# A change to a kernel

A Trainium2 kernel in raw Bass. Each change is traced through the code before it is run; then its result is given, and at the end why.

## The inputs

From the reference program:

~~~python
kernel_name = 'mk_prb_d1_jaxref_r8_114a4e'
~~~

The reference program's inputs, by name, type and shape:

~~~text
L0_attn_x: float32 [4, 512, 256]
L0_attn_wq: float32 [256, 2048]
L0_attn_w_down: float32 [256, 128]
L0_attn_w_up: float32 [128, 4096]
L0_attn_wo: float32 [2048, 256]
L0_ffn_gate_w: float32 [8, 256]
L0_ffn_w1: float32 [8, 256, 176]
L0_ffn_w2: float32 [8, 176, 256]
L0_ffn_w3: float32 [8, 256, 176]
L0_ffn_sw1: float32 [256, 176]
L0_ffn_sw2: float32 [176, 256]
L0_ffn_sw3: float32 [256, 176]
~~~

## The kernel

This version passes the check below. Parts that the changes do not touch are left out, as marked.

~~~python
from contextlib import ExitStack
import concourse.bass as bass
import numpy as np
from concourse import mybir
B, T, D = 4, 512, 256
H, DH, DL = 16, 128, 128
E, HID, TOP_K = 8, 176, 2
ROUTED_SCALE = 2.5
ROPE_BASE = 10000.0
EPS = 1e-5
SCALE = DH ** -0.5
P = 128
KD = D // P
NT = T // P
TT = B * NT
PAIRS = H // 2
HIDDEN = (E + 1) * HID
HTILES = -(-HIDDEN // P)
FPAIRS = -(-HTILES // 2)
SLOTS = H * B
LEAD = 4
CPARTS = 3
GX = DL + E
BIG = 1e30
DX = D + 2
GROUPS = TT // 2
RTILES = (TOP_K * B * T + E * (P - 1)) // P
STILES = TT
FTILES = STILES + RTILES
F_AT = -3
GAPS = (STILES - 3, STILES - 2)
F_LAST = F_AT + FTILES - 1 + len(GAPS)
UP = 2 * HID
W13, W2C = KD * UP, 2 * D
FCOLS = W13 + W2C
PART = [slice(0, W13), slice(W13, FCOLS)]
# ... lines 37 to 40 left out
I32 = mybir.dt.int32
ALU = mybir.AluOpType
ACT = mybir.ActivationFunctionType
AX = mybir.AxisListType
WQ, WK, WUV, WO = 0, 512, 768, 1024
ATTN_COLS = 1536
W1, W3, W2 = 0, 512, 1024
FFN_COLS = 1536
PT_AT = [0, 512, 896, 1152]
PR_AT = [0, 128, 384, 768]
PROBS = 1280
def cuts(start, count, every):
    edges = [start] + [n for n in range(start + 1, start + count) if n % every == 0] + [start + count]
    return list(zip(edges, edges[1:]))
def moe_attention_kernel(nc, x_d, attn_d, ffn_d, wdown_d, gate_d, cos_d, sin_d, mask_d, ident_d,
                         iota_d, sel_d, out_d):
    with ExitStack() as ctx:
        def sb(name, shape, dt=F32):
            return ctx.enter_context(nc.sbuf_tensor(name, shape, dt))
        def ps(name, shape):
            return ctx.enter_context(nc.psum_tensor(name, shape, F32))
        def sem(name):
            return ctx.enter_context(nc.semaphore(name))
        xs_d = nc.dram_tensor("xs_sorted", (RTILES * P, DX), F32).ap()
        ys_d = nc.dram_tensor("ys_tokens", (1 + P + TT * P, D), F32).ap()
        ws_d = nc.dram_tensor("expert_parts", (E, P, 2 * FCOLS), F32).ap()
# ... lines 67 to 79 left out
        raw_f = sb("raw_f", [P, FCOLS])
# ... lines 81 to 85 left out
        wt = sb("wt", [P, 2, FCOLS], F32R)
# ... lines 87 to 110 left out
        rstd = sb("rstd", [P, 3, TT])
# ... lines 112 to 122 left out
        before = sb("before", [P, P], BF16)
# ... lines 124 to 129 left out
        share = sb("share", [P, 4])
        s_bank = [ps(f"scores{i}", [P, T]) for i in range(2)]
        pt_bank = ps("probs_t", [P, T])
        u_bank = ps("u_acc", [P, T])
        qk_bank = ps("qk_proj", [P, T])
        f_bank = ps("ffn", [P, T])
        out_bank = [ps(f"out_acc{i}", [P, 2, D]) for i in range(2)]
        ld_x, ld_const = [sem(f"ld_x{b}") for b in range(B)], sem("ld_const")
        ld_table, ld_a = sem("ld_table"), sem("ld_a")
        ld_raw, st_part = sem("ld_raw"), [sem(f"st_part{n}") for n in range(3)]
        ld_xs, st_y = [sem(f"ld_xs{i}") for i in range(2)], [sem(f"st_y{i}") for i in range(2)]
        ld_w13, ld_w2 = sem("ld_w13"), sem("ld_w2")
        st_zsum = sem("st_zsum")
        st_zero, st_rows, ld_rows = sem("st_zero"), sem("st_rows"), [sem(f"ld_rows{g}") for g in range(GROUPS)]
        st_out = sem("st_out")
        stats, var_ok, std_ok = sem("stats"), sem("var_ok"), sem("std_ok")
        inv_step = sem("inv_step")
        xn_ok, xt_ok, xhi_ok, xlo_ok = sem("xn_ok"), sem("xt_ok"), sem("xhi_ok"), sem("xlo_ok")
        wd_hi_ok, wd_lo_ok = sem("wd_hi_ok"), sem("wd_lo_ok")
        ct_ok, cthi_ok, ctlo_ok = sem("ct_ok"), sem("cthi_ok"), sem("ctlo_ok")
        c_ok, clo_ok = sem("c_ok"), sem("clo_ok")
        tanh_ok = sem("tanh_ok")
        route_step, chosen_ok, rank_ok, rcopy_ok, place_ok = (sem("route_step"), sem("chosen_ok"), sem("rank_ok"),
                                                              sem("rcopy_ok"), sem("place_ok"))
        const_ok, zero_ok = sem("const_ok"), sem("zero_ok")
        ids_ok, ids2_ok, home_ok = sem("ids_ok"), sem("ids2_ok"), sem("home_ok")
# ... lines 156 to 159 left out
        sh_hi_ok, sh_lo_ok = sem("sh_hi_ok"), sem("sh_lo_ok")
# ... lines 161 to 171 left out
        N_CONST, N_TABLE = 4, 3
# ... lines 173 to 185 left out
        def f32(ap):
            return ap.bitcast(F32)
        def need(eng, semaphore, value):
            if value > 0:
                eng.wait_ge(semaphore, value)
        def flat(ap):
            return ap.rearrange("p t e -> p (t e)")
        def exists(m):
            return 0 <= m < SLOTS
        def where(m):
            return (m // 8) % 2, (m % 8) // 2, m % 2
        def prep(s):
            q, r = s // 8 + 1, s % 8
            return (q, r) if s >= 0 and q < PAIRS else (None, None)
        def ffn_tile(s):
            return s - F_AT - sum(g < s for g in GAPS) if F_AT <= s <= F_LAST and s not in GAPS else None
        def routed(f):
            return f - STILES if f is not None and f >= STILES else None
        def pro_batch(s):
            return s + LEAD + 1 if 0 <= s + LEAD + 1 < B else None
        PICK_AT, PLACE_AT = 0, 2
        RAW_DMAS = [0]
        for e in (E, *range(E)):
            RAW_DMAS.append(RAW_DMAS[-1] + 2 * len(cuts(e * HID, HID, 2 * P)))
            RAW_DMAS.append(RAW_DMAS[-1] + sum(len(cuts(e * HID + n, m, P)) for n, m in ((0, P), (P, HID - P))))
        RAW_DMAS = RAW_DMAS[2:]
        def part_steps(s):
            return (s + 3,) if 0 <= s + 3 < 2 * E else ()
        SCATTERS = {PLACE_AT + 1 + n: 3 + (n % 5 == 4) for n in range(10)}
        def scatter_steps(s):
            n = sum(m for at, m in SCATTERS.items() if at < s)
            return range(n, n + SCATTERS.get(s, 0))
        BACK = {F_LAST + 3: (4, 5), F_LAST + 4: (6, 7), F_LAST + 5: (0, 1), F_LAST + 6: (2, 3)}
        ADDS = {57: (4,), 58: (5,), 59: (6,), 60: (7, 0), 61: (1,), 62: (2,), 63: (3,)}
        ADD_ORDER = [g for at in sorted(ADDS) for g in ADDS[at]]
        def last_head(g, s):
            return max(m for m in range(s - 1) if where(m)[1] == g // 2)
        def groups_added(b):
            return 1 + max(ADD_ORDER.index(g) for g in (2 * b, 2 * b + 1))
        def moves_rows(s):
            return s in SCATTERS
        def late(m):
            return m > F_LAST + 1
        def turn_bank(m, j):
            return f_bank if late(m) and j % 2 else pt_bank
        def back_steps(s):
            return BACK.get(s, ())
        block = ctx.enter_context(nc.Block())
        @block.sync
        def _(sp):
            def expert_up(e):
                up = raw_f[:, 0:W13].rearrange("p (k w n) -> p k w n", k=KD, w=2)
                for a, z in cuts(e * HID, HID, 2 * P):
                    for w, base in enumerate((W1, W3)):
                        src = ffn_d[a // (2 * P)][:, base:base + 2 * D].rearrange("p (k n) -> p k n", k=KD)
                        at = a % (2 * P)
                        sp.dma_start(up[:, :, w, a - e * HID:z - e * HID],
                                     src[:, :, at:at + z - a]).then_inc(ld_raw, 16)
            def expert_down(e):
                for c in range(2):
                    first, rows = e * HID + c * P, min(P, HID - c * P)
                    for a, z in cuts(first, rows, P):
                        src = ffn_d[a // (2 * P)][a % P:a % P + z - a, W2 + a // P % 2 * D:W2 + a // P % 2 * D + D]
                        sp.dma_start(raw_f[a - first:z - first, W13 + c * D:W13 + c * D + D], src).then_inc(ld_raw, 16)
            for b in range(B):
                sp.dma_start(acc[:, NT * b:NT * b + NT, :],
                             x_d[b].rearrange("(i p) d -> p i d", p=P)).then_inc(ld_x[b], 16)
# ... lines 253 to 264 left out
            def zero_rows(n):
                third = RTILES // 3
                sp.dma_start(xs_d.rearrange("(t p) d -> p t d", p=P)[:, n * third:(n + 1) * third, :],
                             zeros.unsqueeze(1).to_broadcast([P, third, DX])).then_inc(st_zero, 16)
            def zero_sums():
                sp.dma_start(ys_d[1:].rearrange("(t p) d -> p t d", p=P),
                             mask[:, 0:D].unsqueeze(1).to_broadcast([P, 1 + TT, D])).then_inc(st_zsum, 16)
            def attn_weights(q):
                sp.wait_ge(wa_hi_ok, q)
                sp.wait_ge(wa_lo_ok, q)
                sp.wait_ge(m_ok, q)
                sp.dma_start(raw_a[:, :], attn_d[q]).then_inc(ld_a, 16)
            def expert_step(n):
                if n > 0:
                    to = ws_d[(n - 1) // 2].rearrange("p (a c) -> p a c", a=2)
                    c = PART[(n - 1) % 2]
                    sp.wait_ge(part_hi_ok, n)
                    sp.dma_start(to[:, 0, c], f32(split[:, 0:c.stop - c.start])).then_inc(st_part[0], 16)
                    sp.wait_ge(part_lo_ok, n)
                    sp.dma_start(to[:, 1, c], raw_f[:, c]).then_inc(st_part[(n - 1) % 2 + 1], 16)
                if n < 2 * E:
                    if n == 0:
                        sp.wait_ge(sh_hi_ok, 1)
                        sp.wait_ge(sh_lo_ok, 1)
                    if n >= 2:
                        sp.wait_ge(st_part[n % 2 + 1], 16 * (n // 2))
                    (expert_up, expert_down)[n % 2](n // 2)
            def rows_in(t):
                if t >= RTILES:
                    return
                if t == 0:
                    sp.wait_ge(st_rows, 16 * TOP_K * TT)
                if t >= 2:
                    sp.wait_ge(fx_ok, t - 1)
                    sp.wait_ge(home_ok, t - 1)
                sp.dma_start(xs[:, t % 2, :], xs_d[t * P:(t + 1) * P, :]).then_inc(ld_xs[t % 2], 16)
            owner_reg = [None]
            def weights_in(t, part):
# ... lines 303 to 316 left out
                c = slice(0, W13) if part == 0 else slice(W13, FCOLS)
                sp.dma_start(f32(wt[:, :, c]), src[:, :, c]).then_inc((ld_w13, ld_w2)[part], 16)
            def results_in(g):
                if g == ADD_ORDER[0]:
                    for i in range(2):
                        sp.wait_ge(st_y[i], 16 * len(range(i, RTILES, 2)))
                sp.dma_start(xn[:, 2 * g:2 * g + 2, 0:D],
                             ys_d[1 + P:][2 * g * P:2 * (g + 1) * P].rearrange("(i p) d -> p i d",
                                                                               p=P)).then_inc(ld_rows[g], 16)
# ... lines 326 to 361 left out
        def _(pe):
            def product(out, pairs, start, stop, **kw):
                n = 0
                for (a_hi, a_lo), (b_hi, b_lo) in pairs:
                    for a, b in ((a_hi, b_hi), (a_hi, b_lo), (a_lo, b_hi)):
                        last = pe.matmul(out, a, b, start=start and n == 0,
                                         stop=stop and n == 3 * len(pairs) - 1, **kw)
                        n += 1
                return last
            def value_output(bank):
                for hp in range(2):
                    last = pe.matmul(bank[:, hp * D:hp * D + D], raw_a[:, WUV + hp * DL:WUV + hp * DL + DL],
                                     raw_a[:, WO + hp * D:WO + hp * D + D], start=True, stop=True)
                last.then_inc(m_ok, 1)
            def x_rows(b, k, bank):
                for i in range(NT):
                    pe.wait_ge(xn_ok, NT * b + i + 1)
                    last = pe.transpose(bank[:, i * P:i * P + P], xn[:, NT * b + i, k * P:k * P + P], ident[:, :])
                last.then_inc(xt_ok, 1)
            def x_of(b):
                return [(xn_hi[:, k, b * T:b * T + T], xn_lo[:, k, b * T:b * T + T]) for k in range(KD)]
            def latent(b, bank):
                pe.wait_ge(xlo_ok, KD * (b + 1))
                product(bank, [((wd_hi[:, k, 0:DL], wd_lo[:, k, 0:DL]), x_of(b)[k]) for k in range(KD)],
                        True, True).then_inc(ct_ok, 1)
            def latent_rows(b):
                for i in range(NT):
                    x = [(hi[:, i * P:i * P + P], lo[:, i * P:i * P + P]) for hi, lo in x_of(b)]
                    last = product(three[:, i, :] if i < 3 else rows_bank[:, 0:GX],
                                   [(x[k], (wd_hi[:, k, :], wd_lo[:, k, :])) for k in range(KD)], True, True)
                last.then_inc(c_ok, 1)
            def ranks():
                pe.wait_ge(chosen_ok, 1)
                pe.wait_ge(add_ok, 2)
                pe.matmul(rank_bank[:, 0:TT * E], before[:, :], chosen[:, :], start=True, stop=True)
                pe.matmul(rank_bank[:, TT * E:2 * TT * E], ones[:, :], chosen[:, :], start=True,
                          stop=True).then_inc(rank_ok, 1)
# ... lines 399 to 493 left out
            def bank_free(f):
                if f <= STILES:
                    need(pe, ysh_ok, f)
                else:
                    pe.wait_ge(yev_ok, f - STILES)
            def sorted_rows(f):
                t = routed(f)
                if t is None:
                    return
                bank_free(f)
                pe.wait_ge(ld_xs[t % 2], 16 * (t // 2 + 1))
                for k in range(KD):
                    last = pe.transpose(f_bank[:, k * P:k * P + P], xs[:, t % 2, k * P:k * P + P], ident[:, :])
                last.then_inc(fx_ok, 1)
            def hidden(f):
# ... lines 509 to 511 left out
                if t is None:
                    bank_free(f)
                    if f == 0:
                        pe.wait_ge(m_lo_ok, 1)
                        pe.wait_ge(sh_hi_ok, 1)
                        pe.wait_ge(sh_lo_ok, 1)
                    x = [(xn_hi[:, k, f * P:f * P + P], xn_lo[:, k, f * P:f * P + P]) for k in range(KD)]
                else:
# ... lines 520 to 524 left out
            def hidden_rows(f):
                if f is None:
                    return
                pe.wait_ge(g_ok, f + 1)
                for c in range(2):
                    last = pe.transpose(f_bank[:, c * P:c * P + P], g[:, c * P:c * P + P], ident[:, :])
                last.then_inc(gt_ok, 1)
            def expert_output(f):
                if f is None:
                    return
                t = routed(f)
                pe.wait_ge(glo_ok, f + 1)
                if t is not None:
                    pe.wait_ge(ld_w2, 16 * (t + 1))
                w = [(wt[:, 0, W13 + c * D:W13 + c * D + D], wt[:, 1, W13 + c * D:W13 + c * D + D]) for c in range(2)]
                x = [(g_hi[:, c * P:c * P + P], g_lo[:, c * P:c * P + P]) for c in range(2)]
                product(f_bank[:, 0:D], list(zip(x, w)), True, True).then_inc(y_ok, 1)
            def batch_rows(s):
                b = pro_batch(s)
                if b is None:
                    return
                pe.wait_ge(clo_ok, b)
                pe.wait_ge(tanh_ok, b)
                x_rows(b, 0, u_bank)
                x_rows(b, 1, pt_bank)
            def batch_latents(s):
                b = pro_batch(s)
                if b is None:
                    return
                pe.wait_ge(ctlo_ok, b)
                latent(b, latent_bank)
                latent_rows(b)
# ... lines 557 to 594 left out
        def _(ac):
            def m_parts(p_count, parity, bank):
                ac.wait_ge(m_ok, p_count)
                ac.activation(m_hi[:, parity, :], bank, ACT.Copy).then_inc(m_hi_ok, 1)
            def x_high(b, k, bank):
                ac.wait_ge(xt_ok, KD * b + k + 1)
                ac.activation(xn_hi[:, k, b * T:b * T + T], bank[:, :], ACT.Copy).then_inc(xhi_ok, 1)
            def latent(b, bank):
                ac.wait_ge(ct_ok, b + 1)
                ac.activation(ct_hi[:, b * T:b * T + T], bank, ACT.Copy).then_inc(cthi_ok, 1)
            def latent_rows(b):
                ac.wait_ge(c_ok, b + 1)
                t = NT * b + 3
                ac.activation(c_hi[:, NT * b:t, :], three[:, :, 0:DL], ACT.Copy)
                ac.activation(c_hi[:, t, :], rows_bank[:, 0:DL], ACT.Copy)
                ac.activation(score[:, NT * b:t, :], three[:, :, DL:GX], ACT.Tanh, scale=0.5)
                ac.activation(score[:, t, :], rows_bank[:, DL:GX], ACT.Tanh, scale=0.5).then_inc(tanh_ok, 1)
            def std_of(b):
                t = slice(NT * b, NT * b + NT)
                ac.wait_ge(var_ok, b + 1)
                ac.activation(std[:, t], rstd[:, 0, t], ACT.Sqrt).then_inc(std_ok, 1)
            std_of(0)
            ac.wait_ge(ld_const, 16 * N_CONST)
            ac.activation(wd_hi[:, :, 0:DL], wd_r, ACT.Copy).then_inc(wd_hi_ok, 1)
            ac.activation(wd_hi[:, :, DL:GX], gate_r[:, :, :], ACT.Copy).then_inc(wd_hi_ok, 1)
            for k in range(KD):
                x_high(0, k, s_bank[k])
            std_of(1)
            ac.wait_ge(ld_a, 16)
            ac.activation(wa_hi[:, 0, :], raw_a[:, 0:WUV], ACT.Copy).then_inc(wa_hi_ok, 1)
            m_parts(1, 0, f_bank[:, :])
            ac.wait_ge(zero_ok, 2)
            ac.activation(std[:, 2 * NT:TT], g[:, 0:2 * NT], ACT.Tanh)
            def batch_latents(b):
                if b is None:
                    return
                latent(b, latent_bank)
                latent_rows(b)
            def shared_parts():
                ac.wait_ge(ld_raw, 16 * RAW_DMAS[0])
                for c in PART:
                    last = ac.activation(wt[:, 0, c], raw_f[:, c], ACT.Copy)
                last.then_inc(sh_hi_ok, 1)
            def expert_parts(n):
                ac.wait_ge(ld_raw, 16 * RAW_DMAS[n + 1])
                need(ac, st_part[0], 16 * n)
                c = PART[n % 2]
                ac.activation(split[:, 0:c.stop - c.start], raw_f[:, c], ACT.Copy).then_inc(part_hi_ok, 1)
            def swap(m, which):
                if not exists(m):
                    return
                ac.wait_ge(proj_ok, 2 * m + which + 1)
                need(ac, rot_ok[which], m)
                for half in range(2):
                    last = ac.activation(swapped[64 * half:64 * half + 64, which, :],
                                         qk_bank[64 - 64 * half:128 - 64 * half, :], ACT.Copy)
                last.then_inc(swap_ok, 1)
            def rot_parts(m, which):
                if not exists(m):
                    return
                ac.wait_ge(rot_ok[which], m + 1)
                need(ac, score_ok, 4 * (m - 1))
                ac.activation(qk_hi[:, m % 2, which, :], rot[:, which, :], ACT.Copy).then_inc(rhi_ok[which], 1)
            def exps(m, i):
                if not exists(m):
# ... lines 660 to 669 left out
            def pt_parts(m, j):
                if not exists(m):
                    return
                if m > 0:
                    ac.wait_ge(w_ok, 4 * (m - 1) + j + 1)
                ac.wait_ge(pt_ok, 4 * m + j + 1)
                n = T - j * P
                ac.activation(pt_hi[:, PT_AT[j]:PT_AT[j] + n], turn_bank(m, j)[:, 0:n], ACT.Copy).then_inc(pthi_ok, 1)
            def u_parts(m):
                if not exists(m):
                    return
                need(ac, d_ok, 2 * m)
                ac.wait_ge(w_ok, 4 * (m + 1))
                ac.activation(u_hi[:, :], u_bank[:, :], ACT.Copy).then_inc(uhi_ok, 1)
            def sorted_parts(f):
                t = routed(f)
                if t is None:
                    return
                need(ac, hu_ok, f)
                ac.wait_ge(fx_ok, t + 1)
                ac.activation(xs_hi[:, :], f_bank[:, 0:D], ACT.Copy).then_inc(xshi_ok, 1)
            def tanh(f):
                if f is None:
                    return
                need(ac, gated_ok, f)
                ac.wait_ge(hu_ok, f + 1)
                ac.activation(th[:, :], f_bank[:, 0:HID], ACT.Tanh, scale=0.5).then_inc(th_ok, 1)
            def g_parts(f):
                if f is None:
                    return
                need(ac, y_ok, f)
                ac.wait_ge(gt_ok, f + 1)
                ac.activation(g_hi[:, :], f_bank[:, 0:2 * P], ACT.Copy).then_inc(ghi_ok, 1)
            def result(f):
                t = routed(f)
                if t is None:
                    return
                need(ac, st_y[t % 2], 16 * (t // 2))
                ac.wait_ge(y_ok, f + 1)
                ac.wait_ge(home_ok, t + 1)
                ac.activation(ysb[:, t % 2, :], f_bank[:, 0:D], ACT.Copy,
                              scale=share[:, t % 4:t % 4 + 1]).then_inc(yev_ok, 1)
            def weights(s):
                q, r = prep(s)
                if r == 2:
                    need(ac, proj_ok, 16 * (q - 1))
                    ac.wait_ge(ld_a, 16 * (q + 1))
                    ac.activation(wa_hi[:, q % 2, :], raw_a[:, 0:WUV], ACT.Copy).then_inc(wa_hi_ok, 1)
                if r == 3:
                    need(ac, d_ok, 16 * (q - 1))
                    m_parts(q + 1, q % 2, out_bank[0][:, :, :].rearrange("p n d -> p (n d)"))
            for s in range(-LEAD, SLOTS):
# ... lines 722 to 738 left out
                g_parts(f)
                rot_parts(s + 3, 1)
                pt_parts(s + 1, 1)
                for n in part_steps(s):
                    expert_parts(n)
                if s == -LEAD:
                    latent(b1, latent_bank)
                swap(s + 4, 0)
                if s == -LEAD:
                    shared_parts()
                    latent_rows(b1)
                if b is not None:
                    x_high(b, 0, u_bank)
                    x_high(b, 1, pt_bank)
        @block.gpsimd
        def _(pool):
            pool.memset(raw_f[:, W13 + D:FCOLS], 0.0).then_inc(zero_ok, 1)
            pool.memset(g[:, :], 0.0).then_inc(zero_ok, 1)
            pool.memset(u_lo[:, 0:DX].bitcast(U32), 0).then_inc(zero_ok, 1)
            pool.memset(scan[:, :, 0:TT + 1, :], 0.0).then_inc(const_ok, 1)
            pool.memset(tiles_of[:, :, 0:E], 0.0).then_inc(const_ok, 1)
            pool.memset(ones[:, :], 1.0).then_inc(const_ok, 1)
            pool.wait_ge(ld_const, 16 * N_CONST)
            pool.tensor_scalar(iota_e[:, :], iota[:, :], 1.0, -float(E), ALU.mult, ALU.add).then_inc(const_ok, 1)
            for n in range(2):
                pool.tensor_scalar(steps_r[:, n, :], iota[:, :], float(P), float(n * E * P), ALU.mult,
                                   ALU.add).then_inc(const_ok, 1)
            for n in range(5):
                pool.tensor_scalar(steps_t[:, n, :], iota[:, :], 1.0, float(n * E), ALU.mult,
                                   ALU.add).then_inc(const_ok, 1)
            def weights_low(q):
                pool.wait_ge(wa_hi_ok, q + 1)
                pool.tensor_tensor(wa_lo[:, q % 2, :], raw_a[:, 0:WUV], f32(wa_hi[:, q % 2, :]),
                                   ALU.subtract).then_inc(wa_lo_ok, 1)
            weights_low(0)
            pool.wait_ge(ld_table, 16 * N_TABLE)
            def shared_parts():
                pool.wait_ge(sh_hi_ok, 1)
                for c in PART:
                    last = pool.tensor_tensor(wt[:, 1, c], raw_f[:, c], f32(wt[:, 0, c]), ALU.subtract)
                last.then_inc(sh_lo_ok, 1)
            def sin_product(m, which):
                if not exists(m):
                    return
                pool.wait_ge(swap_ok, 2 * m + which + 1)
                if which == 1:
                    pool.wait_ge(rot_ok[0], m + 1)
                pool.tensor_tensor(swapped[:, which, :], swapped[:, which, :], sin_t[:, :],
                                   ALU.mult).then_inc(sinm_ok[which], 1)
            def rotate(m, which):
                if not exists(m):
                    return
                pool.wait_ge(cosm_ok[which], m + 1)
                pool.wait_ge(sinm_ok[which], m + 1)
                pool.tensor_tensor(rot[:, which, :], rot[:, which, :], swapped[:, which, :],
                                   ALU.add).then_inc(rot_ok[which], 1)
            def rot_parts(m, which):
                if not exists(m):
                    return
                pool.wait_ge(rhi_ok[which], m + 1)
                pool.tensor_tensor(qk_lo[:, m % 2, which, :], rot[:, which, :], f32(qk_hi[:, m % 2, which, :]),
                                   ALU.subtract).then_inc(rlo_ok[which], 1)
            def scatter(n):
                k, t = divmod(n, TT)
# ... lines 803 to 813 left out
            def result_home(f):
# ... lines 815 to 822 left out
                pool.indirect_dma_start(out=ys_d,
                                        out_offset=bass.IndirectOffsetOnAxis(ap=home[:, t % 4:t % 4 + 1], axis=0),
                                        in_=ysb[:, t % 2, :], in_offset=None,
                                        compute_op=ALU.add).then_inc(st_y[t % 2], 16)
            def row_homes(f):
                t = routed(f)
                if t is None:
                    return
                pool.wait_ge(ld_xs[t % 2], 16 * (t // 2 + 1))
                need(pool, st_y[t % 2], 16 * (t // 2 - 1))
                pool.tensor_copy(share[:, t % 4:t % 4 + 1], xs[:, t % 2, D + 1:DX])
                pool.tensor_scalar(home[:, t % 4:t % 4 + 1], xs[:, t % 2, D:D + 1], first_id[:, 0:1], None,
                                   ALU.max).then_inc(home_ok, 1)
            def add_routed(group, s):
                pool.wait_ge(ld_rows[group], 16)
                pool.wait_ge(add_ok, NT * (last_head(group, s) + 1))
                a = acc[:, 2 * group:2 * group + 2, :]
                pool.tensor_tensor(a, a, xn[:, 2 * group:2 * group + 2, 0:D], ALU.add).then_inc(yadd_ok, 1)
            for s in range(-LEAD, SLOTS):
                q, r = prep(s)
# ... lines 843 to 846 left out
                    for n in scatter_steps(s)[:2]:
                        scatter(n)
                else:
                    rotate(s + 3, 1)
                rot_parts(s + 3, 0)
                rot_parts(s + 3, 1)
                sin_product(s + 4, 0)
                if s == -LEAD:
                    shared_parts()
                if r == 2:
                    weights_low(q)
                for n in scatter_steps(s)[2:]:
                    scatter(n)
                result_home(ffn_tile(s - 1))
                row_homes(ffn_tile(s + 1))
                for group in ADDS.get(s, ()):
                    add_routed(group, s)
                if s == -LEAD + 1:
                    pool.tensor_scalar(before[:, :], mask[:, T - P:T], -1.0, None, ALU.is_lt).then_inc(const_ok, 1)
        @block.vector
        def _(ve):
            steps = {"route": 0, "inv": 0, "adds": 0, "shared": 0}
            def step(ins):
                steps["route"] += 1
                ins.then_inc(route_step, 1)
                ve.wait_ge(route_step, steps["route"])
            def variance(b):
                ve.wait_ge(ld_x[b], 16)
                need(ve, inv_step, b)
                for i in range(NT):
                    last = ve.bn_stats(bn[:, i, :], acc[:, NT * b + i, :])
                last.then_inc(stats, 1)
                ve.wait_ge(stats, b + 1)
                for i in range(NT):
                    last = ve.bn_aggr(mv[:, NT * b + i, :], bn[:, i, :])
                last.then_inc(inv_step, 1)
            def newton(v, r, m, out):
                step(ve.tensor_tensor(m, r, r, ALU.mult))
                step(ve.scalar_tensor_tensor(out=m, in0=m, scalar=-0.5, in1=v, op0=ALU.mult, op1=ALU.mult))
                step(ve.scalar_tensor_tensor(out=out, in0=m, scalar=1.5, in1=r, op0=ALU.add, op1=ALU.mult))
            def guarded(b):
                ve.wait_ge(inv_step, b + 1)
                t = slice(NT * b, NT * b + NT)
                ve.tensor_scalar(rstd[:, 0, t], mv[:, t, 1], EPS, None, ALU.add).then_inc(var_ok, 1)
            def inverse_std(b):
                v, r, m = (rstd[:, k, NT * b:NT * b + NT] for k in range(3))
                ve.wait_ge(std_ok, b + 1)
                step(ve.reciprocal(r, std[:, NT * b:NT * b + NT]))
                newton(v, r, m, v)
            def inverse_std_late():
                t = slice(2 * NT, TT)
                v, r, m = (rstd[:, k, t] for k in range(3))
                ve.wait_ge(inv_step, B)
                step(ve.tensor_scalar(v, mv[:, t, 1], EPS, None, ALU.add))
                step(ve.tensor_scalar(r.bitcast(I32), v.bitcast(I32), -0.5, 1597463007.0, ALU.mult, ALU.add))
                newton(v, r, m, r)
                newton(v, r, m, r)
                newton(v, r, m, v)
            def normalised(b):
                for t in range(NT * b, NT * b + NT):
                    ve.tensor_scalar(xn[:, t, 0:D], acc[:, t, :], mv[:, t, 0:1],
                                     rstd[:, 0, t:t + 1], ALU.subtract, ALU.mult).then_inc(xn_ok, 1)
            def x_low(b, k, bank):
                ve.wait_ge(xhi_ok, KD * b + k + 1)
                ve.tensor_tensor(xn_lo[:, k, b * T:b * T + T], bank[:, :],
                                 f32(xn_hi[:, k, b * T:b * T + T]), ALU.subtract).then_inc(xlo_ok, 1)
            def latent_low(b, bank):
                ve.wait_ge(cthi_ok, b + 1)
                ve.tensor_tensor(ct_lo[:, b * T:b * T + T], bank,
                                 f32(ct_hi[:, b * T:b * T + T]), ALU.subtract).then_inc(ctlo_ok, 1)
            def latent_rows(b):
                ve.wait_ge(tanh_ok, b + 1)
                t = NT * b + 3
                ve.tensor_tensor(c_lo[:, NT * b:t, :], three[:, :, 0:DL], f32(c_hi[:, NT * b:t, :]), ALU.subtract)
                ve.tensor_tensor(c_lo[:, t, :], rows_bank[:, 0:DL], f32(c_hi[:, t, :]),
                                 ALU.subtract).then_inc(clo_ok, 1)
            def m_parts(p_count, parity, bank):
                ve.wait_ge(m_hi_ok, p_count)
                ve.tensor_tensor(m_lo[:, parity, :], bank, f32(m_hi[:, parity, :]),
                                 ALU.subtract).then_inc(m_lo_ok, 1)
            variance(0)
            guarded(0)
            inverse_std(0)
            normalised(0)
            ve.wait_ge(wd_hi_ok, 2)
            ve.tensor_tensor(wd_lo[:, :, 0:DL], wd_r, f32(wd_hi[:, :, 0:DL]), ALU.subtract).then_inc(wd_lo_ok, 1)
            ve.tensor_tensor(wd_lo[:, :, DL:GX], gate_r[:, :, :], f32(wd_hi[:, :, DL:GX]),
                             ALU.subtract).then_inc(wd_lo_ok, 1)
            variance(1)
            guarded(1)
            for k in range(KD):
                x_low(0, k, s_bank[k])
            m_parts(1, 0, f_bank[:, :])
            inverse_std(1)
            normalised(1)
            variance(2)
            variance(3)
            def batch_latents(b):
                if b is None:
                    return
                latent_low(b, latent_bank)
                latent_rows(b)
            ve.wait_ge(ld_table, 16 * N_TABLE)
            def row_ids():
                below = route_m[:, 0:P]
                ve.wait_ge(const_ok, 3 + 1 + 2 + 5)
                step(ve.tensor_scalar(below, mask[:, T - P:T], -1.0, None, ALU.is_ge))
                step(ve.tensor_reduce(first_id[:, :], below, AX.X, ALU.add))
                ve.tensor_scalar(xn[:, :, D], steps_r[:, :, :].rearrange("p n e -> p (n e)"), first_id[:, 0:1],
                                 float(P), ALU.add, ALU.add).then_inc(ids_ok, 1)
            all_t = [P, TT, E]
            numbers = iota_e[:, :].unsqueeze(1).to_broadcast(all_t)
            def route_scores():
                ve.wait_ge(tanh_ok, B)
                ve.wait_ge(const_ok, 3 + 1 + 2 + 5)
                step(ve.tensor_scalar(score[:, :, :], score[:, :, :], 0.5, 0.5, ALU.mult, ALU.add))
            def route_best(k):
                of = (score, work)[k]
                step(ve.tensor_reduce(best[:, k, :], of[:, :, :], AX.X, ALU.max))
                step(ve.tensor_tensor(pick[:, k, :, :], of[:, :, :],
                                      best[:, k, :].unsqueeze(2).to_broadcast(all_t), ALU.is_equal))
                step(ve.tensor_tensor(pick[:, k, :, :], pick[:, k, :, :], numbers, ALU.mult))
            def route_pick(k):
                step(ve.tensor_reduce(best_e[:, :], pick[:, k, :, :], AX.X, ALU.min))
                step(ve.tensor_tensor(pick[:, k, :, :], numbers, best_e[:, :].unsqueeze(2).to_broadcast(all_t),
                                      ALU.is_equal))
                if k == 0:
                    step(ve.scalar_tensor_tensor(out=work[:, :, :], in0=pick[:, 0, :, :], scalar=-4.0,
                                                 in1=score[:, :, :], op0=ALU.mult, op1=ALU.add))
                else:
                    ve.tensor_tensor(chosen[:, :].rearrange("p (t e) -> p t e", e=E), pick[:, 0, :, :],
                                     pick[:, 1, :, :], ALU.add).then_inc(chosen_ok, 1)
            def route_weights():
                step(ve.tensor_tensor(tsum[:, 0, :], best[:, 0, :], best[:, 1, :], ALU.add))
                step(ve.tensor_scalar(tsum[:, 0, :], tsum[:, 0, :], 1e-20, None, ALU.add))
                step(ve.reciprocal(tsum[:, 1, :], tsum[:, 0, :]))
                for k, to in enumerate((xn[:, :, D + 1], topw[:, :])):
                    last = ve.scalar_tensor_tensor(out=to, in0=best[:, k, :], scalar=0.5 * ROUTED_SCALE,
                                                   in1=tsum[:, 1, :], op0=ALU.mult, op1=ALU.mult)
                last.then_inc(weights_ok, 1)
            def copy_ranks():
                ve.wait_ge(rank_ok, 1)
                ve.tensor_copy(ranks_of, rank_bank[:, 0:2 * TT * E]).then_inc(rcopy_ok, 1)
# ... lines 990 to 992 left out
            def place_counts():
                ve.wait_ge(rcopy_ok, 1)
                step(ve.tensor_copy(scan[:, 0, TT + 1:2 * TT, :], count[:, 0:TT - 1, :]))
                for n, d in enumerate((1, 2, 4, 8)):
                    step(ve.tensor_tensor(scan[:, (n + 1) % 2, TT:2 * TT, :], scan[:, n % 2, TT:2 * TT, :],
                                          scan[:, n % 2, TT - d:2 * TT - d, :], ALU.add))
            def place_tiles():
                step(ve.tensor_tensor(best_e[:, 0:E], scan[:, 0, 2 * TT - 1, :], count[:, TT - 1, :], ALU.add))
                ve.tensor_tensor(score[:, :, :], scan[:, 0, TT:2 * TT, :], rank, ALU.add)
                step(ve.tensor_tensor(work[:, :, :], best_e[:, 0:E].unsqueeze(1).to_broadcast(all_t),
                                      flat(steps_r[:, :, :]).unsqueeze(2).to_broadcast(all_t), ALU.is_gt))
                step(ve.tensor_reduce(tiles_of[:, 0, E:2 * E], work[:, :, :].rearrange("p t e -> p e t"), AX.X, ALU.add))
            def place_starts():
                for to, of, d in ((1, 0, 1), (2, 1, 2), (1, 2, 4)):
                    step(ve.tensor_tensor(tiles_of[:, to, E:2 * E], tiles_of[:, of, E:2 * E],
                                          tiles_of[:, of, E - d:2 * E - d], ALU.add))
                step(ve.tensor_tensor(tiles_of[:, 2, E:2 * E], ends, tiles_of[:, 0, E:2 * E], ALU.subtract))
                step(ve.scalar_tensor_tensor(out=work[:, :, :],
                                             in0=tiles_of[:, 2, E:2 * E].unsqueeze(1).to_broadcast(all_t),
                                             scalar=float(P), in1=score[:, :, :], op0=ALU.mult, op1=ALU.add))
            def place_rows():
                for k in range(TOP_K):
                    last = ve.tensor_tensor(pick[:, k, :, :], pick[:, k, :, :], work[:, :, :], ALU.mult)
                step(last)
                for k in range(TOP_K):
                    last = ve.tensor_reduce(tsum[:, k, :], pick[:, k, :, :], AX.X, ALU.add)
                step(last)
                ve.tensor_copy(place[:, :, :], tsum[:, :, :]).then_inc(place_ok, 1)
            def place_owners():
                all_o = [P, 40, E]
                step(ve.tensor_tensor(route_t, flat(steps_t[:, :, :]).unsqueeze(2).to_broadcast(all_o),
                                      ends.unsqueeze(1).to_broadcast(all_o), ALU.is_ge))
                step(ve.tensor_reduce(owner_f, route_t, AX.X, ALU.add))
                ve.tensor_scalar(owner[:, :], owner_f, float(E - 1), None, ALU.min).then_inc(place_ok, 1)
            def cos_product(m, which):
                if not exists(m):
                    return
                ve.wait_ge(swap_ok, 2 * m + which + 1)
                need(ve, rlo_ok[which], m)
                ve.tensor_tensor(rot[:, which, :], qk_bank[:, :], cos_t[:, :], ALU.mult).then_inc(cosm_ok[which], 1)
            def rotate(m, which):
                if not exists(m):
                    return
                ve.wait_ge(cosm_ok[which], m + 1)
                ve.wait_ge(sinm_ok[which], m + 1)
                ve.tensor_tensor(rot[:, which, :], rot[:, which, :], swapped[:, which, :],
                                 ALU.add).then_inc(rot_ok[which], 1)
            def row_max(m, i):
                if not exists(m):
                    return
                ve.wait_ge(score_ok, 4 * m + NT - i)
                n = (i + 1) * P
                a = s_bank[i % 2][:, 0:n]
                ve.tensor_tensor_reduce(a, a, mask[:, T - n:T], -SCALE, 3e38, ALU.add, ALU.min,
                                        nbias[:, m % 2, i:i + 1]).then_inc(max_ok, 1)
            def invert_sums(m):
                if not exists(m):
                    return
                ve.wait_ge(exp_ok, 4 * m + NT)
                ve.reciprocal(rsum[:, m % 4, :], sums[:, m % 4, :]).then_inc(rsum_ok, 1)
            def pt_parts(m, j):
                if not exists(m):
                    return
                ve.wait_ge(pthi_ok, 4 * m + j + 1)
                n = T - j * P
                c = slice(PT_AT[j], PT_AT[j] + n)
                ve.tensor_tensor(pt_lo[:, c], turn_bank(m, j)[:, 0:n], f32(pt_hi[:, c]), ALU.subtract).then_inc(ptlo_ok, 1)
            def u_parts(m):
                if not exists(m):
                    return
                if m == 0:
                    ve.wait_ge(st_zero, 16 * 3)
                ve.wait_ge(uhi_ok, m + 1)
                ve.tensor_tensor(u_lo[:, :], u_bank[:, :], f32(u_hi[:, :]), ALU.subtract).then_inc(ulo_ok, 1)
# ... lines 1067 to 1082 left out
            def expert_parts(n):
                ve.wait_ge(part_hi_ok, n + 1)
                c = PART[n % 2]
                ve.tensor_tensor(raw_f[:, c].bitcast(F32R), raw_f[:, c], f32(split[:, 0:c.stop - c.start]),
                                 ALU.subtract).then_inc(part_lo_ok, 1)
            def sorted_parts(f):
                t = routed(f)
                if t is None:
                    return
                ve.wait_ge(xshi_ok, t + 1)
                ve.tensor_tensor(xs_lo[:, :], f_bank[:, 0:D], f32(xs_hi[:, :]), ALU.subtract).then_inc(xslo_ok, 1)
            def gate_h(f):
                if f is None:
                    return
                ve.wait_ge(th_ok, f + 1)
                need(ve, g_ok, f)
                ve.scalar_tensor_tensor(out=gated[:, :], in0=th[:, :], scalar=1.0, in1=f_bank[:, 0:HID],
                                        op0=ALU.add, op1=ALU.mult).then_inc(gated_ok, 1)
            def gate_up(f):
                if f is None:
                    return
                ve.wait_ge(gated_ok, f + 1)
                need(ve, gt_ok, f)
                ve.tensor_tensor(g[:, 0:HID], gated[:, :], f_bank[:, HID:UP], ALU.mult).then_inc(g_ok, 1)
            def g_parts(f):
                if f is None:
                    return
                ve.wait_ge(ghi_ok, f + 1)
                ve.tensor_tensor(g_lo[:, :], f_bank[:, 0:2 * P], f32(g_hi[:, :]), ALU.subtract).then_inc(glo_ok, 1)
            def add_shared(f):
                if f is None or routed(f) is not None:
                    return
                ve.wait_ge(y_ok, f + 1)
                need(ve, add_ok, steps["adds"])
                a = acc[:, f, :]
                ve.scalar_tensor_tensor(out=a, in0=f_bank[:, 0:D], scalar=0.5, in1=a, op0=ALU.mult,
                                        op1=ALU.add).then_inc(ysh_ok, 1)
                steps["shared"] += 1
            for s in range(-LEAD, SLOTS + 1):
# ... lines 1122 to 1149 left out
                cos_product(s + 3, 1)
                gate_h(f)
                gate_up(f)
                row_max(s + 2, 2)
                if moves_rows(s):
                    rotate(s + 3, 1)
                pt_parts(s + 1, 0)
                if s > -LEAD:
                    batch_latents(b1)
                u_parts(s)
                if r == 3:
                    m_parts(q + 1, q % 2, out_bank[0][:, :, :].rearrange("p n d -> p (n d)"))
                if s == PICK_AT + 1:
                    copy_ranks()
                invert_sums(s + 1)
                row_max(s + 2, 1)
                g_parts(f)
                pt_parts(s + 1, 1)
                add_head(s, 0)
                cos_product(s + 4, 0)
                if s == -LEAD:
                    batch_latents(b1)
                    inverse_std_late()
                if s == PICK_AT - 1:
                    row_ids()
                if b is not None:
                    x_low(b, 0, u_bank)
                    x_low(b, 1, pt_bank)
                    if b + 1 < B:
                        normalised(b + 1)
def _pairs_of_heads(wq, w_up, wo):
    halves = np.concatenate([np.arange(0, DH, 2), np.arange(1, DH, 2)])
    blob = np.zeros((PAIRS, P, ATTN_COLS), wq.dtype)
    q = wq.reshape(KD, P, PAIRS, 2, DH)[..., halves]
    blob[:, :, WQ:WK] = q.transpose(2, 1, 0, 3, 4).reshape(PAIRS, P, -1)
    kv = w_up.reshape(DL, PAIRS, 2, 2, DH)
    blob[:, :, WK:WUV] = kv[:, :, :, 0, :][..., halves].transpose(1, 0, 2, 3).reshape(PAIRS, P, -1)
    blob[:, :, WUV:WO] = kv[:, :, :, 1, :].transpose(1, 3, 2, 0).reshape(PAIRS, P, -1)
    blob[:, :, WO:] = wo.reshape(PAIRS, 2, DH, D).transpose(0, 2, 1, 3).reshape(PAIRS, P, -1)
    return blob
def _pairs_of_hidden(w1, w3, w2, sw1, sw3, sw2):
    n = FPAIRS * 2 * P
    up = np.zeros((2, D, n), w1.dtype)
    down = np.zeros((n, D), w1.dtype)
    for e in range(E + 1):
        at = slice(e * HID, (e + 1) * HID)
        up[0, :, at], up[1, :, at], down[at] = (w1[e], w3[e], w2[e]) if e < E else (sw1, sw3, sw2)
    blob = np.zeros((FPAIRS, P, FFN_COLS), w1.dtype)
    u = up.reshape(2, KD, P, FPAIRS, 2 * P).transpose(3, 2, 0, 1, 4)
    blob[:, :, W1:W2] = u.reshape(FPAIRS, P, -1)
    blob[:, :, W2:] = down.reshape(FPAIRS, 2, P, D).transpose(0, 2, 1, 3).reshape(FPAIRS, P, -1)
    return blob
def _constants():
# ... lines 1203 to 1208 left out
    iota = np.tile(np.arange(E, dtype=np.float32), (P, 1))
# ... lines 1210 to 1212 left out
    sel = np.where(np.tile(chosen, (CPARTS, 1)), bf16_one, np.uint16(0))
# ... lines 1214 to 1216 left out
def kernel(**inputs):
# ... lines 1218 to 1220 left out
    ins = {
        "x": np.ascontiguousarray(a["L0_attn_x"]),
        "attn": _pairs_of_heads(a["L0_attn_wq"], a["L0_attn_w_up"], a["L0_attn_wo"]),
        "ffn": _pairs_of_hidden(a["L0_ffn_w1"], a["L0_ffn_w3"], a["L0_ffn_w2"],
                                a["L0_ffn_sw1"], a["L0_ffn_sw3"], a["L0_ffn_sw2"]),
        "wdown": np.ascontiguousarray(a["L0_attn_w_down"]),
# ... lines 1227 to 1230 left out
    aps = {name: nc.dram_tensor(f"in_{name}", v.shape, mybir.dt.from_np(v.dtype), kind="ExternalInput").ap()
           for name, v in ins.items()}
    out = nc.dram_tensor("out", (B, T, D), F32, kind="ExternalOutput").ap()
# ... lines 1234 to 1238 left out
~~~

## The check

Each version is built for the chip and then run in the instruction-level simulator with its race detector on. The run must end, and the outputs must be finite and agree with the reference within bounds. A version can fail by a data race, a semaphore race, a deadlock, NaN or inf, wrong values, a read of memory that it has not written, or a refusal by the build. The simulator fills memory that was never written with NaN and refuses most reads of bytes that still belong to an earlier tile.

## Change 1, to the kernel above

~~~diff
--- before.py
+++ after.py
@@ -208,7 +208,7 @@
         for e in (E, *range(E)):
             RAW_DMAS.append(RAW_DMAS[-1] + 2 * len(cuts(e * HID, HID, 2 * P)))
             RAW_DMAS.append(RAW_DMAS[-1] + sum(len(cuts(e * HID + n, m, P)) for n, m in ((0, P), (P, HID - P))))
-        RAW_DMAS = RAW_DMAS[2:]
+        UP_DMAS, RAW_DMAS = RAW_DMAS[1], RAW_DMAS[2:]
         def part_steps(s):
             return (s + 3,) if 0 <= s + 3 < 2 * E else ()
         SCATTERS = {PLACE_AT + 1 + n: 3 + (n % 5 == 4) for n in range(10)}
@@ -284,8 +284,8 @@
                     sp.dma_start(to[:, 1, c], raw_f[:, c]).then_inc(st_part[(n - 1) % 2 + 1], 16)
                 if n < 2 * E:
                     if n == 0:
-                        sp.wait_ge(sh_hi_ok, 1)
-                        sp.wait_ge(sh_lo_ok, 1)
+                        sp.wait_ge(sh_hi_ok, 2)
+                        sp.wait_ge(sh_lo_ok, 2)
                     if n >= 2:
                         sp.wait_ge(st_part[n % 2 + 1], 16 * (n // 2))
                     (expert_up, expert_down)[n % 2](n // 2)
@@ -534,6 +534,9 @@
                     return
                 t = routed(f)
                 pe.wait_ge(glo_ok, f + 1)
+                if f == 0:
+                    pe.wait_ge(sh_hi_ok, 2)
+                    pe.wait_ge(sh_lo_ok, 2)
                 if t is not None:
                     pe.wait_ge(ld_w2, 16 * (t + 1))
                 w = [(wt[:, 0, W13 + c * D:W13 + c * D + D], wt[:, 1, W13 + c * D:W13 + c * D + D]) for c in range(2)]
@@ -630,11 +633,10 @@
                     return
                 latent(b, latent_bank)
                 latent_rows(b)
-            def shared_parts():
-                ac.wait_ge(ld_raw, 16 * RAW_DMAS[0])
-                for c in PART:
-                    last = ac.activation(wt[:, 0, c], raw_f[:, c], ACT.Copy)
-                last.then_inc(sh_hi_ok, 1)
+            def shared_parts(n):
+                ac.wait_ge(ld_raw, 16 * (UP_DMAS, RAW_DMAS[0])[n])
+                c = PART[n]
+                ac.activation(wt[:, 0, c], raw_f[:, c], ACT.Copy).then_inc(sh_hi_ok, 1)
             def expert_parts(n):
                 ac.wait_ge(ld_raw, 16 * RAW_DMAS[n + 1])
                 need(ac, st_part[0], 16 * n)
@@ -745,8 +747,9 @@
                     latent(b1, latent_bank)
                 swap(s + 4, 0)
                 if s == -LEAD:
-                    shared_parts()
+                    shared_parts(0)
                     latent_rows(b1)
+                    shared_parts(1)
                 if b is not None:
                     x_high(b, 0, u_bank)
                     x_high(b, 1, pt_bank)
@@ -773,10 +776,9 @@
             weights_low(0)
             pool.wait_ge(ld_table, 16 * N_TABLE)
             def shared_parts():
-                pool.wait_ge(sh_hi_ok, 1)
-                for c in PART:
-                    last = pool.tensor_tensor(wt[:, 1, c], raw_f[:, c], f32(wt[:, 0, c]), ALU.subtract)
-                last.then_inc(sh_lo_ok, 1)
+                for n, c in enumerate(PART):
+                    pool.wait_ge(sh_hi_ok, n + 1)
+                    pool.tensor_tensor(wt[:, 1, c], raw_f[:, c], f32(wt[:, 0, c]), ALU.subtract).then_inc(sh_lo_ok, 1)
             def sin_product(m, which):
                 if not exists(m):
                     return
@@ -940,7 +942,6 @@
             inverse_std(1)
             normalised(1)
             variance(2)
-            variance(3)
             def batch_latents(b):
                 if b is None:
                     return
@@ -1169,12 +1170,14 @@
                 cos_product(s + 4, 0)
                 if s == -LEAD:
                     batch_latents(b1)
-                    inverse_std_late()
+                    variance(3)
                 if s == PICK_AT - 1:
                     row_ids()
                 if b is not None:
                     x_low(b, 0, u_bank)
                     x_low(b, 1, pt_bank)
+                    if s == -LEAD:
+                        inverse_std_late()
                     if b + 1 < B:
                         normalised(b + 1)
 def _pairs_of_heads(wq, w_up, wo):
~~~

### Trace

1. The diff, hunk by hunk.
- `UP_DMAS, RAW_DMAS = RAW_DMAS[1], RAW_DMAS[2:]`: a new count beside the old list.
- `expert_step(0)` on SP: the waits on `sh_hi_ok` and `sh_lo_ok` go from 1 to 2. This guards `raw_f`.
- `expert_output` on PE: for `f == 0`, waits for 2 on both semaphores. This guards `wt[:, :, W13:]`.
- ACT `shared_parts(n)`: one part per call, waiting on `ld_raw` at `16 * (UP_DMAS, RAW_DMAS[0])[n]`; it reads `raw_f` and writes `wt[:, 0]`.
- ACT loop at `s == -LEAD`: part 0, `latent_rows(b1)`, part 1.
- Pool `shared_parts`: waits for `n + 1` per part and increments `sh_lo_ok` per part, on `wt[:, 1]`.
- DVE: `variance(3)` leaves the prologue; at `s == -LEAD` it replaces `inverse_std_late()`, which moves between `x_low(b, 1, ...)` and `normalised(b + 1)`. Touches `bn`, `mv`, `rstd`, `stats`, `inv_step`.

2. Counts. The first `e` is `E = 8`. `cuts(1408, 176, 256)` splits at 1536 only, giving 2 cuts and 2 * 2 = 4 DMAs, so entry 1 is 4. For the down part, `cuts(1408, 128, 128)` has one piece (1408 = 11 * 128, and 1536 is the end), and `cuts(1536, 48, 128)` has one piece. Entry 2 is 6. The right side is evaluated before assignment, so `UP_DMAS = 4` and `RAW_DMAS[0] = 6`. The numbers match what `expert_up(8)` and `expert_down(8)` issue. ACT now waits for 64, then for 96.

3. Hi and lo handoff. ACT increments `sh_hi_ok` to 1 after columns 0:W13 and to 2 after W13:FCOLS. Pool waits for 1, subtracts part 0, then waits for 2 and subtracts part 1. PE `hidden(0)` keeps its waits for 1 and 1; these now cover only the up columns. The body of `hidden` is partly left out, but its up operands correspond to W13. `expert_output(0)` reads `wt[:, 0, W13 + ...]` and `wt[:, 1, W13 + ...]` after both counts reach 2. Later shared tiles come after that wait on the same PE stream. The down reads are covered.

4. Does SP overwrite `raw_f` too early? `expert_step(0)` calls `expert_up(0)`, which writes columns 0:W13. It waits for 2 on both, so all ACT and Pool reads of both parts are complete. `expert_down(0)` comes in step 1, later on SP. Closed by `sp.wait_ge(sh_lo_ok, 2)`.

5. Could ACT and Pool lock up? Part 1 on ACT follows `latent_rows(b1)`, whose wait is `ac.wait_ge(c_ok, b1 + 1)`. With LEAD = 4, `pro_batch(-4) = 1`; `b1` is set in left-out lines, and the prologue's `x_high(0, ...)` points to batch 0. PE produces `c_ok` after `xlo_ok` reaches 2, from the DVE prologue. That chain needs no `sh_hi_ok` or `sh_lo_ok` in the printed code: the first PE wait on them is in the FFN at f = 0, s = -3. Pool stays in `shared_parts` longer, and the -4 iteration of DVE after its latents waits on `ld_x[3]`, `xhi_ok` and its own counters. No cycle appears.

6. DVE move. `variance(3)` waits for `ld_x[3]` and `inv_step` 3, which variance(0), (1) and (2) supply, so `bn` is free to reuse. It adds `stats` to 4 and `inv_step` to 4. `inverse_std_late` then passes `ve.wait_ge(inv_step, B)` with B = 4. `acc` for batch 3 is still untouched x: `add_shared` starts at f = 0, s = -2.

7. Placement. `b` is 1 at s = -4, so the nested `if s == -LEAD` runs, and `normalised(2)` follows it. Its `rstd[:, 0, t]` for t = 8..11 was written by the last `newton(v, r, m, v)`, and each step ends with `ve.wait_ge(route_step, ...)`. `normalised(3)` at s = -3 also finds its values. `x_low(1, k)` uses neither `rstd` nor `mv`. The `steps["route"]` count follows the traced order, so the values stay consistent. No fault here.

8. The new wait for 64 on `ld_raw`. Which DMAs can increment it? `expert_up(8)` has `.then_inc(ld_raw, 16)` four times, and `expert_down(8)` has the same increment on the same semaphore twice. The calls for the shared expert are in left-out lines 253 to 264 of the SP block. They must precede `expert_step(0)`, because that step waits for `sh_hi_ok`, and in the version before the change `sh_hi_ok` came only after all six transfers (96). So neither the up nor the down issue could have waited on `sh_hi_ok` or `sh_lo_ok`; the diff changes no line there.

9. Does anything hold the down transfers until the up ones land? Inside the printed helpers there is no wait between `dma_start` calls. The diff adds no SP wait on `ld_raw` or on `sh_hi_ok` at 1. A hidden SP wait on `ld_raw` cannot be ruled out, but no printed line shows one. Without it, six DMAs are outstanding on one semaphore.

10. Can 64 be reached with an up transfer unfinished? Yes: three up transfers plus one down transfer give 48 + 16 = 64. Partial counts mix as well. The Trainium skill's page on DMA bandwidth and descriptors says that completion is not FIFO per issuing engine, and that with two transfers in flight on one semaphore the later one's early engine completions can fill the earlier one's count. Nothing evens the finish of the `[48 rows]` down piece and the strided up pieces.

11. Consequence: ACT may read `raw_f[:, 0:W13]` while the last up DMA still writes it. The wait at 64 can be satisfied by different sets of increments. Before the change the sole wait was at 96, the total issued, which only all six complete.

12. Is the same pattern present in the routed experts, which would show it is tolerated? `expert_step(n)` issues batch n only after `part_hi_ok` reaches n, and `expert_parts(n - 1)` raises that after `ld_raw` reached the full total for n - 1. So each wait equals everything issued so far. `st_part`, `ld_xs`, `st_y`, `ld_x` and `ld_rows` are split by slot or batch. No printed wait takes a partial count of transfers certain to be in flight together; the 64 is the odd one out.

13. Weighing. The split of hi and lo, the SP and PE guards and the DVE move all close. The fault left is `ac.wait_ge(ld_raw, 16 * UP_DMAS)`, which the down DMAs' increments can also meet. The semaphore ambiguity is met at the wait itself, ahead of the data race on `raw_f` that would follow. The remaining doubt is the unseen SP issue order in the left-out lines. The forecast is a semaphore race.

Verdict before the run: it fails with a semaphore race (chance of passing: 17 in 100).

### Result

The version failed with a semaphore race.

~~~text
SemaphoreRace: Activation (I-7855) waits for semaphore $107 ld_raw >= 64, which can be met by SP (I-65) (incremented it to 16), SP (I-66) (incremented it to 32), SP (I-67) (incremented it to 48), SP (I-68) (incremented it to 64) and also by SP (I-67) (incremented it to 48), SP (I-68) (incremented it to 64), SP (I-69) (incremented it to 80), SP (I-70) (incremented it to 96): on hardware the wait may pass after either.
~~~

## Trying a fix

Step 10 found this fault: Activation's wait for `ld_raw >= 64` can be met by SP I-65 to I-68, or with help from I-69 and I-70, the down transfers. The up transfers need a count of their own; no other printed wait shares the slip.

~~~diff
--- before.py
+++ after.py
@@ -138,4 +138,5 @@
         ld_table, ld_a = sem("ld_table"), sem("ld_a")
         ld_raw, st_part = sem("ld_raw"), [sem(f"st_part{n}") for n in range(3)]
+        ld_shup = sem("ld_shup")
         ld_xs, st_y = [sem(f"ld_xs{i}") for i in range(2)], [sem(f"st_y{i}") for i in range(2)]
         ld_w13, ld_w2 = sem("ld_w13"), sem("ld_w2")
@@ -209,5 +210,6 @@
             RAW_DMAS.append(RAW_DMAS[-1] + 2 * len(cuts(e * HID, HID, 2 * P)))
             RAW_DMAS.append(RAW_DMAS[-1] + sum(len(cuts(e * HID + n, m, P)) for n, m in ((0, P), (P, HID - P))))
-        UP_DMAS, RAW_DMAS = RAW_DMAS[1], RAW_DMAS[2:]
+        UP_DMAS = RAW_DMAS[1]
+        RAW_DMAS = [n - UP_DMAS for n in RAW_DMAS[2:]]
         def part_steps(s):
             return (s + 3,) if 0 <= s + 3 < 2 * E else ()
@@ -241,5 +243,5 @@
                         at = a % (2 * P)
                         sp.dma_start(up[:, :, w, a - e * HID:z - e * HID],
-                                     src[:, :, at:at + z - a]).then_inc(ld_raw, 16)
+                                     src[:, :, at:at + z - a]).then_inc(ld_shup if e == E else ld_raw, 16)
             def expert_down(e):
                 for c in range(2):
@@ -635,5 +637,5 @@
                 latent_rows(b)
             def shared_parts(n):
-                ac.wait_ge(ld_raw, 16 * (UP_DMAS, RAW_DMAS[0])[n])
+                ac.wait_ge((ld_shup, ld_raw)[n], 16 * (UP_DMAS, RAW_DMAS[0])[n])
                 c = PART[n]
                 ac.activation(wt[:, 0, c], raw_f[:, c], ACT.Copy).then_inc(sh_hi_ok, 1)
~~~

Part 0 waits for all 64 on `ld_shup`, part 1 for all 32 on `ld_raw`. Expert 0's loads follow both shared parts, so neither wait can be met another way. Later totals drop by four transfers, matching `expert_parts`. The risk lies in left-out lines: shared loads issued without `expert_up(E)`, or another wait on `ld_raw`, would upset the counts. The shared helper makes that unlikely; the moved variance work also appears ordered. Chance of passing: 87 in 100.

The patched version passed the check.

The run confirms that `ld_shup` for the shared up transfers removes the reported race and hides no second fault that the check finds; the patched version was not run on a chip. The patch cures the fault and keeps every part of the change, at the price of one semaphore. Giving `expert_down(E)` the separate semaphore, with the waits to match, should also do; it was not run. Naming I-69 and I-70 as "the down transfers", and testing `e == E`, guessed at left-out SP calls; the pass fits both.

## Why change 1 failed

The deciding rule is printed in the message ("on hardware the wait may pass after either"): where nothing orders the outstanding transfers among themselves, a wait at a partial count says nothing of which of them supplied it. Before the change, the single wait took the whole total that had been issued, which only all the shared transfers together reach.

A chip could be harmed too: ACT could copy unfinished up weights into `wt[:, 0, c]`. Not run.

The trace in hindsight. Steps 2 and 8 to 11 decided it, and they hold. The message settles the doubt of steps 9 and 13 about the left-out SP lines: no wait there holds the later transfers back until the earlier ones land. Step 5 rested on left-out lines for `b1`. Step 12's sweep did not examine `ld_w13` and `ld_w2`, whose issuing lines are partly left out; its account of `expert_step` holds. Steps 6 and 7 close the move of `variance(3)`; the patched version keeps that move and passed, which agrees with them, though no run tested the move alone.

To carry over. When a wait on a shared DMA semaphore takes a partial count, check that every increment it does not count is ordered after the wait or after the increments that it counts; issue order on one queue does not make the first increments belong to the first transfers.
